# A change to a kernel

A Trainium2 kernel in Tile for eight cores. Each change is traced through the code before it is run; then its result is given, and at the end why.

## The inputs

From the reference program:

~~~python
kernel_name = 'mk_prb_d1_jaxref_r4_a6d52a'
~~~

The reference program's inputs, by name, type and shape, before any split over the cores:

~~~text
L0_attn_x: bfloat16 [1, 4096, 256]
L0_attn_Wq: bfloat16 [256, 256]
L0_attn_bq: bfloat16 [256]
L0_attn_Wk: bfloat16 [256, 256]
L0_attn_bk: bfloat16 [256]
L0_attn_Wv: bfloat16 [256, 256]
L0_attn_bv: bfloat16 [256]
L0_attn_Wo: bfloat16 [256, 256]
L0_attn_bo: bfloat16 [256]
L0_attn_gamma: bfloat16 [256]
L0_attn_beta: bfloat16 [256]
L0_attn_W1: bfloat16 [256, 1024]
L0_attn_b1: bfloat16 [1024]
L0_attn_W2: bfloat16 [1024, 256]
L0_attn_b2: bfloat16 [256]
L0_ffn_gate_w: bfloat16 [8, 256]
L0_ffn_gate_b: bfloat16 [8]
L0_ffn_up_w: bfloat16 [8, 816, 256]
L0_ffn_up_b: bfloat16 [8, 816]
L0_ffn_gp_w: bfloat16 [8, 816, 256]
L0_ffn_gp_b: bfloat16 [8, 816]
L0_ffn_down_w: bfloat16 [8, 256, 816]
L0_ffn_down_b: bfloat16 [8, 256]
~~~

## The kernel

This version passes the check below. Lines that stand in the diff are not repeated here, as marked.

~~~python
import concourse.bass as bass
from concourse import mybir
from concourse.dve_ops import TENSOR_MUL_SAT
FP = mybir.dt.float32
BF = mybir.dt.bfloat16
I32 = mybir.dt.int32
I16 = mybir.dt.int16
U32 = mybir.dt.uint32
ACT = mybir.ActivationFunctionType
ALU = mybir.AluOpType
AX = mybir.AxisListType
ENG = mybir.EngineType
NEG = -1e30
BIG = 3.0e38
def input_shard_spec():
    return {}
def kernel(tc, ins, outs):
    nc = tc.nc
    x = ins["L0_attn_x"][0]
    out = outs[0][0]
    D, T, E, F, FF = 256, 512, 8, 816, 1024
    scale = 32.0 ** -0.5
    why = "the core index is in range(8)"
# ... lines 24 to 34 stand in the diff
        lstart = nc.s_assert_within(pid_s * T - (pid_s > 0) * 64, 0, 4032, skip_runtime_bounds_check_because=why)
        rstart = nc.s_assert_within(pid_s * T + T - (pid_s > 6) * 64, 0, 4032, skip_runtime_bounds_check_because=why)
        nc.sync.dma_start(out=own[:], in_=x[bass.ds(pid_s * T, T), :].rearrange("(t p) d -> p t d", p=128))
# ... lines 38 to 168 stand in the diff
            for c0, c1 in ((0, 512), (512, 640)):
# ... lines 170 to 199 stand in the diff
        top = cp.tile([128, 4, 8], FP, name="top")
# ... lines 201 to 221 stand in the diff
        L = cp.tile([128, 2, 4, E], FP, name="L")
        i8 = iota8[:].broadcast_to([128, 4, E])
        for r in range(2):
            ir = idf[:, :, r:r + 1].broadcast_to([128, 4, E])
            nc.vector.tensor_tensor(out=M[:, r], in0=i8, in1=ir, op=ALU.is_equal)
            nc.vector.tensor_tensor(out=L[:, r], in0=i8, in1=ir, op=ALU.is_gt)
# ... lines 228 to 240 stand in the diff
        cnt = cp.tile([128, 2, E], I32, name="cnt")
        nc.vector.tensor_scalar(cnt[:, 0, :], p2[:, 0:E], 1.0, None, ALU.max)
        nc.vector.tensor_copy(cnt[:, 1, :], p2[:, E:2 * E])
        pos = cp.tile([128, 4, E], FP, name="pos")
        posl = cp.tile([128, 4, E], FP, name="posl")
        nc.vector.tensor_copy(pos[:], pos_ps)
        nc.vector.tensor_tensor(out=posl[:], in0=pos[:], in1=sel[:, 0], op=ALU.mult)
# ... lines 248 to 263 stand in the diff
                if et == ENG.PE:
                    eng.move_shape([eng.shape_register(8 + e)], [[(0, n)]])
                if et == ENG.Activation:
                    eng.move_shape([eng.shape_register(8 + e)], [[(1, n), (512, 7)]])
        def pe(ap, e):
            return ap.shape_from_register(nc.tensor.shape_register(e))
        def ac(ap, e):
            return ap.shape_from_register(nc.scalar.shape_register(e))
# ... lines 272 to 405 stand in the diff
            for c in range(4):
# ... lines 407 to 429 stand in the diff
~~~

## The check

Each version is built for the chip and then run in the instruction-level simulator with its race detector on. The run must end, and the outputs must be finite and agree with the reference within bounds. A version can fail by a data race, a semaphore race, a deadlock, NaN or inf, wrong values, a read of memory that it has not written, or a refusal by the build. The simulator fills memory that was never written with NaN and refuses most reads of bytes that still belong to an earlier tile. Tile gives a tile its slot at its first write; tiles of one tag take their slots in the order in which the code first writes them, while other ready work may be reordered; a deadlock over slots is found when the kernel is built. The race detector takes semaphore waits and drains, with what follows from them, as order. Queue order serves between TensorE's matmuls and transposes, except in the row-tile case below; on another engine it does not order a compute instruction's write after an earlier compute instruction's read, whatever the distance. It also counts as data races, when nothing orders them, two engines on one PSUM bank and 32-partition quadrant, reads included; two matmuls from different row tiles of one tiling mode into one bank and quadrant; and two Pool instructions in which different Q7 cores both read or both write the same 16 partitions, the cores being counted from each operand's start partition. A wait on an engine's compute instruction covers its earlier compute instructions. Most reads of SBUF or PSUM bytes last written under another tensor's name are refused, padding included.

## Change 1, to the kernel above

~~~diff
--- before.py
+++ after.py
@@ -24,11 +24,18 @@
     with tc.sbuf_pool(name="const", bufs=1) as cp, \
          tc.sbuf_pool(name="work", bufs=2) as wp, \
          tc.psum_pool(name="psS", bufs=2) as psS, \
+         tc.psum_pool(name="psA", bufs=2) as psA, \
          tc.psum_pool(name="psM", bufs=4) as psM:
-        def ps():
-            return psM.tile([128, 512], FP, name="mm", tag="mm")
-        def psb():
-            return psM.tile([128, 1024], BF, name="mmb", tag="mm")
+        def ps(pool=psM):
+            return pool.tile([128, 512], FP, name="mm", tag="mm")
+        def psb(pool=psM):
+            return pool.tile([128, 1024], BF, name="mmb", tag="mm")
+        ident = cp.tile([128, 128], BF, name="ident")
+        nc.gpsimd.memset(ident[:], 0.0)
+        nc.gpsimd.affine_select(out=ident[:], in_=ident[:], compare_op=ALU.not_equal, fill=1.0,
+                                base=0, pattern=[[-1, 128]], channel_multiplier=1)
+        mhalf = cp.tile([128, 8], FP, name="mhalf")
+        nc.gpsimd.memset(mhalf[:], -0.5)
         pid_s = nc.sync.partition_id()
         own = cp.tile([128, 4, D], BF, name="x_own")
         halo = cp.tile([128, D], BF, name="x_halo")
@@ -38,131 +45,130 @@
         nc.sync.dma_start(out=halo[0:64, :], in_=x[bass.ds(lstart, 64), :])
         nc.sync.dma_start(out=halo[64:128, :], in_=x[bass.ds(rstart, 64), :])
         W = {}
-        for n in ("Wk", "Wq", "Wv", "Wo"):
+        def load_w(n):
             W[n] = cp.tile([128, 2, D], BF, name=n)
             nc.sync.dma_start(out=W[n][:], in_=ins["L0_attn_" + n][:, :].rearrange("(k p) n -> p k n", p=128))
-        wq, wk, wv, wo = W["Wq"], W["Wk"], W["Wv"], W["Wo"]
+        for n in ("Wk", "Wq", "Wv"):
+            load_w(n)
         w1 = cp.tile([128, 2, FF], BF, name="w1")
         w2 = cp.tile([128, 8, D], BF, name="w2")
-        RQ, RK, RV, RG, RB, R1, RD, RGW, RGP = 0, 2, 4, 6, 8, 10, 18, 34, 50
-        brow = cp.tile([128, 128], BF, name="brow")
-        nc.gpsimd.memset(brow[:], 0.0)
-        def row(eng, at, n, src):
-            eng.dma_start(out=brow[at:at + n, :], in_=src)
         two = "(a b) -> a b"
-        row(nc.scalar, RQ, 2, ins["L0_attn_bq"][:].rearrange(two, b=128))
-        row(nc.scalar, RK, 2, ins["L0_attn_bk"][:].rearrange(two, b=128))
-        row(nc.scalar, RGW, 16, ins["L0_ffn_gate_w"][:, :].rearrange("e (k b) -> (e k) b", b=128))
-        row(nc.scalar, RV, 2, ins["L0_attn_bv"][:].rearrange(two, b=128))
-        row(nc.gpsimd, RG, 2, ins["L0_attn_gamma"][:].rearrange(two, b=128))
-        row(nc.gpsimd, RB, 2, ins["L0_attn_beta"][:].rearrange(two, b=128))
-        row(nc.gpsimd, R1, 8, ins["L0_attn_b1"][:].rearrange(two, b=128))
-        row(nc.gpsimd, RD, 16, ins["L0_ffn_down_b"][:, :].rearrange("e (k b) -> (e k) b", b=128))
-        gpb, upb = ins["L0_ffn_gp_b"], ins["L0_ffn_up_b"]
-        row(nc.gpsimd, RGP, 48, gpb[:, 0:768].rearrange("e (m b) -> e m b", b=128))
-        row(nc.gpsimd, RGP + 48, 8, gpb[:, 688:816])
-        ubr = cp.tile([128, F], BF, name="ubr")
-        nc.gpsimd.memset(ubr[:], 0.0)
-        nc.gpsimd.dma_start(out=ubr[0:E, :], in_=upb[:, :])
-        bc = cp.tile([128, 4, D], BF, name="bc")
-        for i, n in enumerate(("gamma", "beta", "b2", "bo")):
-            nc.gpsimd.dma_start(out=bc[:, i, :], in_=ins["L0_attn_" + n][None, :].broadcast_to([128, D]))
+        RQ, RK, RV, RGW, NA = 0, 2, 4, 6, 22
+        rowa = cp.tile([NA, 128], BF, name="rowa")
+        for at, n, src in ((RGW, 16, ins["L0_ffn_gate_w"][:, :].rearrange("e (k b) -> (e k) b", b=128)),
+                           (RK, 2, ins["L0_attn_bk"][:].rearrange(two, b=128)),
+                           (RQ, 2, ins["L0_attn_bq"][:].rearrange(two, b=128)),
+                           (RV, 2, ins["L0_attn_bv"][:].rearrange(two, b=128))):
+            nc.scalar.dma_start(out=rowa[at:at + n, :], in_=src)
         gbb = cp.tile([128, 1, E], BF, name="gbb")
         nc.scalar.dma_start(out=gbb[:, 0, :], in_=ins["L0_ffn_gate_b"][None, :].broadcast_to([128, E]))
         gT, uT, dT = [], [], []
+        dL = cp.tile([128, E, D], BF, name="dL")
         for e in range(E):
             g = cp.tile([128, 2, F], BF, name=f"gT{e}")
             u = cp.tile([128, 2, F], BF, name=f"uT{e}")
-            d = cp.tile([128, 7, D], BF, name=f"dT{e}")
+            d = cp.tile([128, 6, D], BF, name=f"dT{e}")
             nc.sync.dma_start_transpose(out=g[:], in_=ins["L0_ffn_gp_w"][e])
             nc.sync.dma_start_transpose(out=u[:], in_=ins["L0_ffn_up_w"][e])
-            nc.sync.dma_start_transpose(out=d[:, 0:6, :], in_=ins["L0_ffn_down_w"][e][:, 0:768])
-            nc.sync.dma_start_transpose(out=d[:, 6:7, :], in_=ins["L0_ffn_down_w"][e][:, 688:816])
-            nc.gpsimd.memset(d[0:80, 6, :], 0.0)
+            if e == 0:
+                load_w("Wo")
+                nc.sync.dma_start_transpose(out=dL[:].rearrange("p e d -> p (e d)").rearrange("p (o n) -> p o n", o=1),
+                                            in_=ins["L0_ffn_down_w"][:, :, 688:816].rearrange("e d f -> (e d) f"))
+            nc.sync.dma_start_transpose(out=d[:], in_=ins["L0_ffn_down_w"][e][:, 0:768])
             gT.append(g); uT.append(u); dT.append(d)
-            if e == 0:
+            if e == 1:
                 nc.sync.dma_start(out=w1[:], in_=ins["L0_attn_W1"][:, :].rearrange("(k p) n -> p k n", p=128))
                 nc.sync.dma_start(out=w2[:], in_=ins["L0_attn_W2"][:, :].rearrange("(k p) n -> p k n", p=128))
-        ident = cp.tile([128, 128], BF, name="ident")
-        nc.gpsimd.memset(ident[:], 0.0)
-        nc.gpsimd.affine_select(out=ident[:], in_=ident[:], compare_op=ALU.not_equal, fill=1.0,
-                                base=0, pattern=[[-1, 128]], channel_multiplier=1)
+        wq, wk, wv, wo = W["Wq"], W["Wk"], W["Wv"], W["Wo"]
+        def down_w(e, m, k):
+            return dT[e][:, m, k * 128:(k + 1) * 128] if m < 6 else dL[:, e, k * 128:(k + 1) * 128]
         ones = cp.tile([128, 128], BF, name="ones")
-        nc.gpsimd.memset(ones[:], 1.0)
+        nc.vector.memset(ones[:], 1.0)
         zero = cp.tile([128, 128], BF, name="zero")
-        nc.gpsimd.memset(zero[:], 0.0)
-        mhalf = cp.tile([128, 8], FP, name="mhalf")
-        nc.gpsimd.memset(mhalf[:], -0.5)
+        nc.vector.memset(zero[:], 0.0)
         tri = cp.tile([128, 128], BF, name="tri")
-        nc.gpsimd.memset(tri[:], 1.0)
-        nc.gpsimd.affine_select(out=tri[:], in_=tri[:], compare_op=ALU.is_ge, fill=0.0,
-                                base=0, pattern=[[1, 128]], channel_multiplier=-1)
+        nc.vector.memset(tri[:], 1.0)
         masks = cp.tile([128, 3, 256], BF, name="masks")
-        nc.gpsimd.memset(masks[:], 0.0)
+        nc.vector.memset(masks[:], 0.0)
+        tab = cp.tile([128, 9, 64], BF, name="tab")
+        nc.vector.memset(tab[:], 0.0)
+        nc.vector.memset(tab[:, 0, :], NEG)
+        nc.vector.memset(tab[:, 8, :], NEG)
+        last = cp.tile([128, 1], FP, name="last")
+        nc.vector.memset(last[:], 1.0)
+        nc.vector.memset(last[0:80, :], 0.0)
+        pid_v = nc.gpsimd.partition_id()
         for i in range(3):
             nc.gpsimd.affine_select(out=masks[:, i, :], in_=masks[:, i, :], compare_op=ALU.is_ge, fill=NEG,
                                     base=0, pattern=[[1, 256]], channel_multiplier=-1)
             nc.gpsimd.affine_select(out=masks[:, i, :], in_=masks[:, i, :], compare_op=ALU.is_ge, fill=NEG,
                                     base=128, pattern=[[-1, 256]], channel_multiplier=1)
-        tab = cp.tile([128, 9, 64], BF, name="tab")
-        nc.gpsimd.memset(tab[:], 0.0)
-        nc.gpsimd.memset(tab[:, 0, :], NEG)
-        nc.gpsimd.memset(tab[:, 8, :], NEG)
-        pid_v = nc.gpsimd.partition_id()
-        nc.gpsimd.tensor_tensor(out=masks[:, 0, 0:64], in0=masks[:, 0, 0:64],
-                                in1=tab[:, bass.ds(pid_v, 1), :], op=ALU.add)
-        nc.gpsimd.tensor_tensor(out=masks[:, 2, 192:256], in0=masks[:, 2, 192:256],
-                                in1=tab[:, bass.ds(pid_v + 1, 1), :], op=ALU.add)
-        iota = cp.tile([128, 1024], I16, name="iota")
-        nc.gpsimd.iota(iota[:], pattern=[[1, 1024]], base=0, channel_multiplier=0)
-        iota8 = cp.tile([128, 1, E], FP, name="iota8")
-        nc.gpsimd.iota(iota8[:], pattern=[[0, 1], [1, E]], base=0, channel_multiplier=0, allow_small_or_imprecise_dtypes=True)
-        iotap = cp.tile([128, 1], FP, name="iotap")
-        nc.gpsimd.iota(iotap[:], pattern=[[0, 1]], base=0, channel_multiplier=1, allow_small_or_imprecise_dtypes=True)
-        yT = []
-        for e in range(3):
-            yT.append(cp.tile([128, 2, 512], BF, name=f"yT{e}"))
-            nc.gpsimd.memset(yT[e][:], 0.0)
-        yT = [yT[e % 3] for e in range(E)]
+            if i == 0:
+                nc.gpsimd.tensor_tensor(out=masks[:, 0, 0:64], in0=masks[:, 0, 0:64],
+                                        in1=tab[:, bass.ds(pid_v, 1), :], op=ALU.add)
         def ln_stats(src, n, nm):
             st = wp.tile([128, n, 6], FP, name="st" + nm)
             mv = wp.tile([128, n, 2], FP, name="mv" + nm)
             for i in range(n):
                 nc.vector.bn_stats(out=st[:, i, :], in_=src(i))
+            for i in range(n):
                 nc.vector.bn_aggr(out=mv[:, i, :], in_=st[:, i, :])
             rs = wp.tile([128, n], FP, name="rs" + nm)
             nc.gpsimd.tensor_scalar(rs[:], mv[:, :, 1], 1e-5, None, ALU.add)
             nc.gpsimd.tensor_tensor(out=rs[:], in0=rs[:], in1=mhalf[:, 0:n], op=ALU.pow)
             return mv, rs
-        mv, rs = ln_stats(lambda i: own[:, i, :] if i < 4 else halo[:], 5, "1")
+        with tc.high_priority():
+            mv, rs = ln_stats(lambda i: own[:, i, :] if i < 4 else halo[:], 5, "1")
         xn = cp.tile([128, 5, D], BF, name="xn")
         for i in (4, 0, 1, 2, 3):
             src = own[:, i, :] if i < 4 else halo[:]
             nc.vector.tensor_scalar(xn[:, i, :], src, mv[:, i, 0:1], rs[:, i:i + 1], ALU.subtract, ALU.mult)
+        nc.gpsimd.tensor_tensor(out=masks[:, 2, 192:256], in0=masks[:, 2, 192:256],
+                                in1=tab[:, bass.ds(pid_v + 1, 1), :], op=ALU.add)
+        nc.gpsimd.affine_select(out=tri[:], in_=tri[:], compare_op=ALU.is_ge, fill=0.0,
+                                base=0, pattern=[[1, 128]], channel_multiplier=-1)
+        iota8 = cp.tile([128, 1, E], FP, name="iota8")
+        nc.gpsimd.iota(iota8[:], pattern=[[0, 1], [1, E]], base=0, channel_multiplier=0, allow_small_or_imprecise_dtypes=True)
+        iotap = cp.tile([128, 1], FP, name="iotap")
+        nc.gpsimd.iota(iotap[:], pattern=[[0, 1]], base=0, channel_multiplier=1, allow_small_or_imprecise_dtypes=True)
+        iota = cp.tile([128, 1024], I16, name="iota")
+        nc.gpsimd.iota(iota[:], pattern=[[1, 1024]], base=0, channel_multiplier=0)
         xT = cp.tile([128, 2, 512], BF, name="xT")
         for k in range(2):
-            p = psb()
+            p = psb(psA)
             for t in range(4):
                 nc.tensor.transpose(p[:, t * 128:(t + 1) * 128], own[:, t, k * 128:(k + 1) * 128], ident[:])
             nc.scalar.copy(xT[:, k, :], p[:, 0:512])
+        cola = cp.tile([128, NA], FP, name="cola")
+        colab = cp.tile([128, NA], BF, name="colab")
+        p = psb(psA)
+        nc.tensor.transpose(p[:, 0:NA], rowa[:], ident[0:NA, 0:NA])
+        nc.vector.tensor_copy(cola[:], p[:, 0:NA])
+        nc.vector.tensor_copy(colab[:], p[:, 0:NA])
+        qb = cp.tile([128, 2], FP, name="qb")
+        nc.vector.tensor_scalar(qb[:], cola[:, RQ:RQ + 2], scale, None, ALU.mult)
+        gwT = colab[:, RGW:RGW + 16].rearrange("p (e k) -> p k e", k=2)
+        pgate = ps(psA)
+        for t in range(4):
+            for k in range(2):
+                nc.tensor.matmul(pgate[:, t * E:(t + 1) * E], xT[:, k, t * 128:(t + 1) * 128], gwT[:, k, :],
+                                 start=k == 0, stop=k == 1)
+        for k in range(2):
+            nc.tensor.matmul(pgate[:, 32:40], ones[:], gwT[:, k, :], start=k == 0, stop=k == 1)
         xnT = cp.tile([128, 2, 640], BF, name="xnT")
         for k in range(2):
             p = psb()
+            for t in range(4):
+                nc.tensor.transpose(p[:, t * 128:(t + 1) * 128], xn[:, t, k * 128:(k + 1) * 128], ident[:])
             nc.tensor.transpose(p[:, 512:640], xn[:, 4, k * 128:(k + 1) * 128], ident[:])
-            for t in range(4):
-                nc.tensor.transpose(p[:, t * 128:(t + 1) * 128], xn[:, t, k * 128:(k + 1) * 128], ident[:])
-            nc.vector.tensor_copy(xnT[:, k, 64:576], p[:, 0:512])
-            nc.vector.tensor_copy(xnT[:, k, 0:64], p[:, 512:576])
-            nc.vector.tensor_copy(xnT[:, k, 576:640], p[:, 576:640])
-        bcol = cp.tile([128, 128], FP, name="bcol")
-        bcolb = cp.tile([128, 128], BF, name="bcolb")
-        p = psb()
-        nc.tensor.transpose(p[:, 0:128], brow[:], ident[:])
-        nc.vector.tensor_copy(bcol[:], p[:, 0:128])
-        nc.vector.tensor_copy(bcolb[:], p[:, 0:128])
-        def col(r):
-            return bcol[:, r:r + 1]
-        gwT = bcolb[:, RGW:RGW + 16].rearrange("p (e k) -> p k e", k=2)
+            if k == 0:
+                nc.vector.tensor_copy(xnT[:, k, 64:576], p[:, 0:512])
+                nc.vector.tensor_copy(xnT[:, k, 0:64], p[:, 512:576])
+                nc.vector.tensor_copy(xnT[:, k, 576:640], p[:, 576:640])
+            else:
+                nc.scalar.copy(xnT[:, k, 64:576], p[:, 0:512])
+                nc.scalar.copy(xnT[:, k, 0:64], p[:, 512:576])
+                nc.scalar.copy(xnT[:, k, 576:640], p[:, 576:640])
         qT = cp.tile([128, 2, 512], BF, name="qT")
         kT = cp.tile([128, 2, 640], BF, name="kT")
         for m in range(2):
@@ -170,30 +176,23 @@
                 p = ps()
                 for k in range(2):
                     nc.tensor.matmul(p[:, 0:c1 - c0], wk[:, k, m * 128:(m + 1) * 128], xnT[:, k, c0:c1], start=k == 0, stop=k == 1)
-                nc.scalar.activation(kT[:, m, c0:c1], p[:, 0:c1 - c0], ACT.Identity, bias=col(RK + m))
+                nc.scalar.activation(kT[:, m, c0:c1], p[:, 0:c1 - c0], ACT.Identity, bias=cola[:, RK + m:RK + m + 1])
             p = ps()
             for k in range(2):
                 nc.tensor.matmul(p[:], wq[:, k, m * 128:(m + 1) * 128], xnT[:, k, 64:576], start=k == 0, stop=k == 1)
-            nc.scalar.activation(qT[:, m, :], p[:], ACT.Identity, bias=col(RQ + m))
+            nc.scalar.activation(qT[:, m, :], p[:], ACT.Identity, bias=qb[:, m:m + 1], scale=scale)
         v = cp.tile([128, 5, 8, 33], BF, name="v")
-        nc.gpsimd.memset(v[:, :, :, 32:33], 1.0)
+        nc.vector.memset(v[:, :, :, 32:33], 1.0)
         for j in range(5):
             p = ps()
             for k in range(2):
                 nc.tensor.matmul(p[:, 0:D], xnT[:, k, j * 128:(j + 1) * 128], wv[:, k, :], start=k == 0, stop=k == 1)
-            nc.vector.tensor_copy(v[:, j, :, 0:32], p[:, 0:D].rearrange("p (h d) -> p h d", h=8))
+            nc.scalar.copy(v[:, j, :, 0:32], p[:, 0:D].rearrange("p (h d) -> p h d", h=8))
         lg = cp.tile([128, 4, E], FP, name="lg")
-        p = ps()
-        for t in range(4):
-            for k in range(2):
-                nc.tensor.matmul(p[:, t * E:(t + 1) * E], xT[:, k, t * 128:(t + 1) * 128], gwT[:, k, :],
-                                 start=k == 0, stop=k == 1)
-        for k in range(2):
-            nc.tensor.matmul(p[:, 32:40], ones[:], gwT[:, k, :], start=k == 0, stop=k == 1)
         G = cp.tile([128, 1, E], FP, name="G")
-        nc.vector.tensor_copy(G[:, 0, :], p[:, 32:40])
+        nc.vector.tensor_copy(G[:, 0, :], pgate[:, 32:40])
         nc.vector.tensor_tensor(out=lg[:], in0=G[:].broadcast_to([128, 4, E]), in1=mv[:, 0:4, 0:1].broadcast_to([128, 4, E]), op=ALU.mult)
-        nc.vector.tensor_tensor(out=lg[:], in0=p[:, 0:32].rearrange("p (t e) -> p t e", t=4), in1=lg[:], op=ALU.subtract)
+        nc.vector.tensor_tensor(out=lg[:], in0=pgate[:, 0:32].rearrange("p (t e) -> p t e", t=4), in1=lg[:], op=ALU.subtract)
         rs3 = rs[:].rearrange("p (t o) -> p t o", o=1)[:, 0:4, :]
         nc.vector.tensor_tensor(out=lg[:], in0=lg[:], in1=rs3.broadcast_to([128, 4, E]), op=ALU.mult)
         nc.vector.tensor_tensor(out=lg[:], in0=lg[:], in1=gbb[:].broadcast_to([128, 4, E]), op=ALU.add)
@@ -201,21 +200,8 @@
         idx = cp.tile([128, 4, 8], U32, name="idx")
         for t in range(4):
             nc.vector.max(out=top[:, t, :], in_=lg[:, t, :])
+        for t in range(4):
             nc.vector.max_index(idx[:, t, :], top[:, t, :], lg[:, t, :])
-        ex = cp.tile([128, 4, E], FP, name="ex")
-        nc.vector.tensor_tensor(out=ex[:], in0=top[:], in1=top[:, :, 0:1].broadcast_to([128, 4, E]), op=ALU.subtract)
-        nc.scalar.activation(ex[:], ex[:], ACT.Exp)
-        Z = cp.tile([128, 4], FP, name="Z")
-        nc.vector.tensor_reduce(out=Z[:], in_=ex[:], axis=AX.X, op=ALU.add)
-        nc.vector.scalar_tensor_tensor(Z[:], Z[:], 1e-20, ex[:, :, 0], ALU.mult, ALU.add)
-        nc.vector.tensor_tensor(out=Z[:], in0=Z[:], in1=ex[:, :, 1], op=ALU.add)
-        nc.vector.reciprocal(Z[:], Z[:])
-        meta = cp.tile([128, 2, 4, 3], BF, name="meta")
-        for r in range(2):
-            for t in range(4):
-                nc.gpsimd.memset(meta[:, r, t, 0:1], 128.0 * t)
-            nc.gpsimd.tensor_copy(meta[:, r, :, 1], iotap[:].broadcast_to([128, 4]))
-            nc.vector.tensor_tensor(out=meta[:, r, :, 2], in0=ex[:, :, r], in1=Z[:], op=ALU.mult)
         idf = cp.tile([128, 4, 2], FP, name="idf")
         nc.vector.tensor_copy(idf[:], idx[:, :, 0:2])
         M = cp.tile([128, 2, 4, E], FP, name="M")
@@ -228,13 +214,13 @@
         sel = cp.tile([128, 2, 4, E], BF, name="sel")
         nc.vector.tensor_tensor(out=sel[:, 0], in0=M[:, 0], in1=M[:, 1], op=ALU.add)
         nc.vector.tensor_tensor(out=sel[:, 1], in0=L[:, 0], in1=L[:, 1], op=ALU.add)
-        p = ps()
+        p = ps(psA)
         pos_ps = p[:, 0:32].rearrange("p (t e) -> p t e", t=4)
         nc.tensor.matmul(p[:, 0:32], tri[:], sel[:, 0].rearrange("p t e -> p (t e)"), start=True, stop=False, skip_group_check=True)
         for s in range(1, 4):
             nc.tensor.matmul(p[:, s * E:32], ones[:], sel[:, 0, 0:4 - s].rearrange("p t e -> p (t e)"),
                              start=False, stop=s == 3, skip_group_check=True)
-        p2 = ps()
+        p2 = ps(psA)
         for r in range(2):
             for t in range(4):
                 nc.tensor.matmul(p2[:, r * E:(r + 1) * E], ones[:], sel[:, r, t, :], start=t == 0, stop=t == 3)
@@ -248,16 +234,40 @@
         nc.vector.tensor_scalar(posl[:], posl[:], -1.0, None, ALU.add)
         offb = p2[:, E:2 * E].rearrange("p (o e) -> p o e", o=1).broadcast_to([128, 4, E])
         nc.vector.tensor_tensor(out=pos[:], in0=offb, in1=pos[:], op=ALU.add)
-        gp = cp.tile([128, 2, 4], FP, name="gp")
-        for r in range(2):
-            nc.vector.tensor_tensor(out=M[:, r], in0=M[:, r], in1=pos[:], op=ALU.mult)
-            nc.vector.tensor_reduce(out=gp[:, r], in_=M[:, r], axis=AX.X, op=ALU.add)
-        nc.vector.tensor_scalar(gp[:], gp[:], -1.0, None, ALU.add)
+        RG, RB, R1, RD, RGP, NB = 0, 2, 4, 12, 28, 84
+        rowb = cp.tile([NB, 128], BF, name="rowb")
+        gpb, upb = ins["L0_ffn_gp_b"], ins["L0_ffn_up_b"]
+        for at, n, src in ((RGP, 48, gpb[:, 0:768].rearrange("e (m b) -> e m b", b=128)),
+                           (RGP + 48, 8, gpb[:, 688:816]),
+                           (RD, 16, ins["L0_ffn_down_b"][:, :].rearrange("e (k b) -> (e k) b", b=128)),
+                           (R1, 8, ins["L0_attn_b1"][:].rearrange(two, b=128)),
+                           (RG, 2, ins["L0_attn_gamma"][:].rearrange(two, b=128)),
+                           (RB, 2, ins["L0_attn_beta"][:].rearrange(two, b=128))):
+            nc.gpsimd.dma_start(out=rowb[at:at + n, :], in_=src)
+        ubr = cp.tile([128, F], BF, name="ubr")
+        nc.vector.memset(ubr[:], 0.0)
+        nc.gpsimd.dma_start(out=ubr[0:E, :], in_=upb[:, :])
+        bc = cp.tile([128, 4, D], BF, name="bc")
+        for i, n in ((3, "bo"), (1, "beta"), (2, "b2"), (0, "gamma")):
+            nc.gpsimd.dma_start(out=bc[:, i, :], in_=ins["L0_attn_" + n][None, :].broadcast_to([128, D]))
+        yT = []
+        for e in range(2):
+            yT.append(cp.tile([128, 2, 512], BF, name=f"yT{e}"))
+            nc.vector.memset(yT[e][:], 0.0)
+        yT = [yT[e % 2] for e in range(E)]
+        colb = cp.tile([128, NB], FP, name="colb")
+        p = psb(psA)
+        nc.tensor.transpose(p[:, 0:NB], rowb[:], ident[0:NB, 0:NB])
+        nc.vector.tensor_copy(colb[:], p[:, 0:NB])
+        nc.vector.memset(colb[0:80, RGP + 48:RGP + 56], 0.0)
+        def col(r):
+            return colb[:, r:r + 1]
         hints = "an expert gets at most one slot per token"
-        offs = [nc.values_load(cnt[0:1, 1, e:e + 1], engines=[ENG.Pool], min_val=0, max_val=1024,
-                               skip_runtime_bounds_check_because=hints) for e in range(E)]
-        for eng, et in ((nc.tensor, ENG.PE), (nc.scalar, ENG.Activation), (nc.vector, ENG.DVE)):
-            for e in range(E):
+        offs = {}
+        def extents(e):
+            offs[e] = nc.values_load(cnt[0:1, 1, e:e + 1], engines=[ENG.Pool], min_val=0, max_val=1024,
+                                     skip_runtime_bounds_check_because=hints)
+            for eng, et in ((nc.tensor, ENG.PE), (nc.scalar, ENG.Activation), (nc.vector, ENG.DVE)):
                 n = nc.values_load(cnt[0:1, 0, e:e + 1], engines=[et], min_val=1, max_val=512,
                                    skip_runtime_bounds_check_because=hints)
                 eng.move_shape([eng.shape_register(e)], [[(1, n)]])
@@ -272,134 +282,201 @@
         def dv(ap, e):
             return ap.shape_from_register(nc.vector.shape_register(e))
         bow = cp.tile([128, D], FP, name="bow")
-        p = ps()
-        for k in range(2):
-            nc.tensor.matmul(p[:, 0:D], bcolb[:, RV + k:RV + k + 1].broadcast_to([128, 128]), wo[:, k, :], start=k == 0, stop=k == 1)
-        nc.vector.tensor_tensor(out=bow[:], in0=p[:, 0:D], in1=bc[:, 3, :], op=ALU.add)
-        nc.gpsimd.tensor_tensor(out=bc[:, 2, :], in0=bc[:, 2, :], in1=bc[:, 1, :], op=ALU.add)
         res = cp.tile([128, 4, D], FP, name="res")
         xres = cp.tile([128, 4, D], FP, name="xres")
-        for t in range(4):
-            nc.gpsimd.tensor_tensor(out=res[:, t, :], in0=xn[:, t, :], in1=bow[:], op=ALU.add)
-            nc.gpsimd.tensor_tensor(out=xres[:, t, :], in0=own[:, t, :], in1=bc[:, 2, :], op=ALU.add)
-        x1pre = cp.tile([128, 4, D], FP, name="x1pre")
+        def residuals():
+            p = ps(psA)
+            for k in range(2):
+                nc.tensor.matmul(p[:, 0:D], colab[:, RV + k:RV + k + 1].broadcast_to([128, 128]), wo[:, k, :], start=k == 0, stop=k == 1)
+            nc.vector.tensor_tensor(out=bow[:], in0=p[:, 0:D], in1=bc[:, 3, :], op=ALU.add)
+            nc.gpsimd.tensor_tensor(out=bc[:, 2, :], in0=bc[:, 2, :], in1=bc[:, 1, :], op=ALU.add)
+            for t in range(4):
+                nc.gpsimd.tensor_tensor(out=res[:, t, :], in0=xn[:, t, :], in1=bow[:], op=ALU.add)
+            for t in range(4):
+                nc.gpsimd.tensor_tensor(out=xres[:, t, :], in0=own[:, t, :], in1=bc[:, 2, :], op=ALU.add)
         z = cp.tile([128, 4, D], BF, name="z")
-        for t in range(4):
+        P, PT, oo = {}, {}, {}
+        def scores(t, bp):
             mi = 0 if t == 0 else (2 if t == 3 else 1)
-            P = wp.tile([128, 8, 256], BF, name="P")
-            mx = wp.tile([128, 2, 4], FP, name="mx")
-            for bp in range(2):
-                S = psS.tile([128, 2, 512], FP, name="S")
+            if bp == 0:
+                P[t] = wp.tile([128, 8, 256], BF, name="P")
+            mx = wp.tile([128, 2, 2], FP, name="mx")
+            S = []
+            for b in range(2):
+                S.append(psS.tile([128, 2, 256], FP, name="S"))
+                nc.tensor.matmul(S[b][:], ident[:], masks[:, mi:mi + 1, :].broadcast_to([128, 2, 256]), start=True, stop=False,
+                                 skip_group_check=True)
+            for o in range(2):
                 for b in range(2):
-                    nc.tensor.matmul(S[:, b, :], ident[:], masks[:, mi:mi + 1, :].broadcast_to([128, 2, 256]), start=True, stop=False,
+                    r = 32 * (2 * bp + b)
+                    nc.tensor.matmul(S[b][:, o, :], qT[r:r + 32, o, t * 128:(t + 1) * 128],
+                                     kT[r:r + 32, o, t * 128:t * 128 + 256], start=False, stop=True,
                                      skip_group_check=True)
+            for b in range(2):
+                nc.vector.tensor_reduce(out=mx[:, b, :], in_=S[b][:], axis=AX.X, op=ALU.max, negate=True)
                 for o in range(2):
-                    for b in range(2):
-                        r = 32 * (2 * bp + b)
-                        nc.tensor.matmul(S[:, b, o * 256:(o + 1) * 256], qT[r:r + 32, o, t * 128:(t + 1) * 128],
-                                         kT[r:r + 32, o, t * 128:t * 128 + 256], start=False, stop=True,
-                                         skip_group_check=True)
-                nc.vector.tensor_reduce(out=mx[:, bp, :], in_=S[:].rearrange("p b (o n) -> p (b o) n", o=2), axis=AX.X, op=ALU.max)
-                nc.vector.tensor_scalar(mx[:, bp, :], mx[:, bp, :], -scale, None, ALU.mult)
-                for b in range(2):
-                    for o in range(2):
-                        nc.scalar.activation(P[:, o * 4 + 2 * bp + b, :], S[:, b, o * 256:(o + 1) * 256], ACT.Exp,
-                                             bias=mx[:, bp, b * 2 + o:b * 2 + o + 1], scale=scale)
-            PT = wp.tile([128, 2, 8, 128], BF, name="PT")
+                    nc.scalar.activation(P[t][:, o * 4 + 2 * bp + b, :], S[b][:, o, :], ACT.Exp, bias=mx[:, b, o:o + 1])
+        def flip(t):
+            PT[t] = wp.tile([128, 2, 8, 128], BF, name="PT")
             for kt in range(2):
-                p = psb()
+                p = psb(psA)
                 for h in range(8):
-                    nc.tensor.transpose(p[:, h * 128:(h + 1) * 128], P[:, h, kt * 128:(kt + 1) * 128], ident[:])
-                nc.vector.tensor_copy(PT[:, kt, :, :], p[:].rearrange("p (h q) -> p h q", h=8))
-            O = ps()
+                    nc.tensor.transpose(p[:, h * 128:(h + 1) * 128], P[t][:, h, kt * 128:(kt + 1) * 128], ident[:])
+                nc.vector.tensor_copy(PT[t][:, kt, :, :], p[:].rearrange("p (h q) -> p h q", h=8))
+        def pv(t):
+            O = ps(psA)
             for h in range(8):
                 for kt in range(2):
-                    nc.tensor.matmul(O[:, h * 33:(h + 1) * 33], PT[:, kt, h, :], v[:, t + kt, h, :],
+                    nc.tensor.matmul(O[:, h * 33:(h + 1) * 33], PT[t][:, kt, h, :], v[:, t + kt, h, :],
                                      start=kt == 0, stop=kt == 1)
             Ov = O[:, 0:264].rearrange("p (h d) -> p h d", h=8)
             rc = wp.tile([128, 8, 1], FP, name="rc")
             nc.vector.reciprocal(rc[:], Ov[:, :, 32:33])
-            o = wp.tile([128, 8, 32], BF, name="o")
-            nc.vector.tensor_tensor(out=o[:], in0=Ov[:, :, 0:32], in1=rc[:].broadcast_to([128, 8, 32]), op=ALU.mult)
+            oo[t] = wp.tile([128, 8, 32], BF, name="o")
+            nc.vector.tensor_tensor(out=oo[t][:], in0=Ov[:, :, 0:32], in1=rc[:].broadcast_to([128, 8, 32]), op=ALU.mult)
+        def proj(t):
             oT = wp.tile([128, 2, 128], BF, name="oT")
-            p = psb()
-            of = o[:].rearrange("p h d -> p (h d)")
+            p = psb(psA)
+            of = oo[t][:].rearrange("p h d -> p (h d)")
             for k in range(2):
                 nc.tensor.transpose(p[:, k * 128:(k + 1) * 128], of[:, k * 128:(k + 1) * 128], ident[:])
             nc.vector.tensor_copy(oT[:], p[:, 0:256].rearrange("p (k q) -> p k q", k=2))
-            p = ps()
+            p = ps(psA)
             for k in range(2):
                 nc.tensor.matmul(p[:, 0:D], oT[:, k, :], wo[:, k, :], start=k == 0, stop=k == 1)
-            nc.vector.tensor_tensor(out=x1pre[:, t, :], in0=p[:, 0:D], in1=res[:, t, :], op=ALU.add)
-            mv2, rs2 = ln_stats(lambda i: x1pre[:, t, :], 1, "2")
-            nc.vector.tensor_scalar(z[:, t, :], x1pre[:, t, :], mv2[:, 0, 0:1], rs2[:, 0:1], ALU.subtract, ALU.mult)
+            x1pre = wp.tile([128, D], FP, name="x1pre")
+            nc.vector.tensor_tensor(out=x1pre[:], in0=p[:, 0:D], in1=res[:, t, :], op=ALU.add)
+            mv2, rs2 = ln_stats(lambda i: x1pre[:], 1, "2")
+            nc.vector.tensor_scalar(z[:, t, :], x1pre[:], mv2[:, 0, 0:1], rs2[:, 0:1], ALU.subtract, ALU.mult)
             x1 = wp.tile([128, D], FP, name="x1")
             nc.gpsimd.tensor_tensor(out=x1[:], in0=z[:, t, :], in1=bc[:, 0, :], op=ALU.mult)
             nc.gpsimd.tensor_tensor(out=xres[:, t, :], in0=x1[:], in1=xres[:, t, :], op=ALU.add)
         x1T = cp.tile([128, 2, 512], BF, name="x1T", tag="xT")
-        for k in range(2):
-            p = psb()
+        hT = cp.tile([128, 8, 512], BF, name="hT")
+        def ffn_in(k):
+            p = psb(psA)
             for t in range(4):
                 nc.tensor.transpose(p[:, t * 128:(t + 1) * 128], z[:, t, k * 128:(k + 1) * 128], ident[:])
             nc.vector.tensor_scalar(x1T[:, k, :], p[:, 0:512], col(RG + k), col(RB + k), ALU.mult, ALU.add)
-        hT = cp.tile([128, 8, 512], BF, name="hT")
-        for m in range(8):
-            p = ps()
+        def ffn_up(m):
+            p = psS.tile([128, 512], FP, name="S")
             for k in range(2):
                 nc.tensor.matmul(p[:], w1[:, k, m * 128:(m + 1) * 128], x1T[:, k, :], start=k == 0, stop=k == 1)
             nc.scalar.activation(hT[:, m, :], p[:], ACT.Gelu, bias=col(R1 + m))
-        for t in range(4):
-            p = ps()
+        def ffn_down(t):
+            p = ps(psA)
             for k in range(8):
                 nc.tensor.matmul(p[:, 0:D], hT[:, k, t * 128:(t + 1) * 128], w2[:, k, :], start=k == 0, stop=k == 7)
             nc.vector.tensor_tensor(out=xres[:, t, :], in0=p[:, 0:D], in1=xres[:, t, :], op=ALU.add)
         Yp = cp.tile([128, 2, 1536], BF, name="Yp")
-        for e in range(E):
+        xg, hh = {}, {}
+        def gather(e):
+            extents(e)
             Pe = wp.tile([128, 4, 512], BF, name="Pe")
             for t in range(4):
                 nc.vector.tensor_scalar(dv(Pe[:, t, :], e), dv(iota[:, 0:512], e), posl[:, t, e:e + 1], None, ALU.is_equal)
-            xg = wp.tile([128, 2, 512], BF, name="xg")
+            xg[e] = wp.tile([128, 2, 512], BF, name="xg")
             for k in range(2):
                 p = ps()
                 for t in range(4):
                     nc.tensor.matmul(pe(p[:], e), xn[:, t, k * 128:(k + 1) * 128], pe(Pe[:, t, :], e), start=t == 0, stop=t == 3)
-                nc.scalar.activation(ac(xg[:, k, :], e), ac(p[:], e), ACT.Copy)
-            hh = wp.tile([128, 7, 512], BF, name="hh")
-            for m in range(7):
-                c0 = m * 128 if m < 6 else 688
-                pg, pu = ps(), ps()
-                for k in range(2):
-                    nc.tensor.matmul(pe(pg[:], e), gT[e][:, k, c0:c0 + 128], pe(xg[:, k, :], e), start=k == 0, stop=k == 1)
-                gs = wp.tile([128, 512], BF, name="gs", bufs=3)
-                r = RGP + (e * 6 + m if m < 6 else 48 + e)
-                nc.scalar.activation(ac(gs[:], e), ac(pg[:], e), ACT.Identity, bias=col(r))
-                nc.tensor.matmul(pe(pu[:], e), ubr[:, c0:c0 + 128], pe(ident[:, e:e + 1].broadcast_to([128, 512]), 8 + e) if False else
-                                 ident[:, e:e + 1].broadcast_to([128, 512]).shape_from_register(nc.tensor.shape_register(8 + e)), start=True, stop=False)
-                for k in range(2):
-                    nc.tensor.matmul(pe(pu[:], e), uT[e][:, k, c0:c0 + 128], pe(xg[:, k, :], e), start=False, stop=k == 1)
-                nc.vector.custom_op(TENSOR_MUL_SAT, out=dv(hh[:, m, :], e), in0=dv(pu[:], e), in1=dv(gs[:], e), s0=BIG, s1=-BIG)
-            nc.scalar.activation(ac(hh[:], 8 + e), ac(hh[:], 8 + e), ACT.Silu)
+                nc.scalar.activation(ac(xg[e][:, k, :], e), ac(p[:], e), ACT.Copy)
+            hh[e] = wp.tile([128, 7, 512], BF, name="hh")
+        def glu(e, m):
+            c0 = m * 128 if m < 6 else 688
+            pg, pu = ps(), ps()
+            for k in range(2):
+                nc.tensor.matmul(pe(pg[:], e), gT[e][:, k, c0:c0 + 128], pe(xg[e][:, k, :], e), start=k == 0, stop=k == 1)
+            gs = wp.tile([128, 512], BF, name="gs", bufs=3)
+            if m < 6:
+                nc.scalar.activation(ac(gs[:], e), ac(pg[:], e), ACT.Identity, bias=col(RGP + e * 6 + m))
+            else:
+                nc.scalar.activation(ac(gs[:], e), ac(pg[:], e), ACT.Identity, bias=col(RGP + 48 + e), scale=last[:])
+            nc.tensor.matmul(pe(pu[:], e), ubr[:, c0:c0 + 128],
+                             ident[:, e:e + 1].broadcast_to([128, 512]).shape_from_register(nc.tensor.shape_register(8 + e)),
+                             start=True, stop=False)
+            for k in range(2):
+                nc.tensor.matmul(pe(pu[:], e), uT[e][:, k, c0:c0 + 128], pe(xg[e][:, k, :], e), start=False, stop=k == 1)
+            nc.vector.custom_op(TENSOR_MUL_SAT, out=dv(hh[e][:, m, :], e), in0=dv(pu[:], e), in1=dv(gs[:], e), s0=BIG, s1=-BIG)
+        def silu(e):
+            nc.scalar.activation(ac(hh[e][:], 8 + e), ac(hh[e][:], 8 + e), ACT.Silu)
+        def down(e):
             for k in range(2):
                 p = ps()
                 for m in range(7):
-                    nc.tensor.matmul(pe(p[:], e), dT[e][:, m, k * 128:(k + 1) * 128], pe(hh[:, m, :], e), start=m == 0, stop=m == 6)
+                    nc.tensor.matmul(pe(p[:], e), down_w(e, m, k), pe(hh[e][:, m, :], e), start=m == 0, stop=m == 6)
                 nc.vector.tensor_scalar(dv(yT[e][:, k, :], e), dv(p[:], e), col(RD + 2 * e + k), None, ALU.add)
             nc.gpsimd.tensor_copy(Yp[:, :, bass.ds(offs[e], 512)], yT[e][:])
-        pm = ps()
-        nc.tensor.matmul(pm[:, 0:32], zero[:], ident[:, 0:32], start=True, stop=False, skip_group_check=True)
-        for r in range(2):
-            for t in range(4):
-                P2 = wp.tile([128, 1024], BF, name="P2", tag="Pe")
-                nc.vector.tensor_scalar(P2[:], iota[:], gp[:, r, t:t + 1], None, ALU.is_equal)
-                for c in range(8):
-                    nc.tensor.matmul(pm[:, c * 4:c * 4 + 3], P2[:, c * 128:(c + 1) * 128], meta[:, r, t, :],
-                                     start=False, stop=(r, t) == (1, 3), skip_group_check=True)
+        meta = cp.tile([128, 2, 4, 3], BF, name="meta")
+        gp = cp.tile([128, 2, 4], FP, name="gp")
         ms = cp.tile([128, 8, 4], FP, name="ms")
-        nc.vector.tensor_copy(ms[:, :, 0:3], pm[:, 0:32].rearrange("p (c f) -> p c f", c=8)[:, :, 0:3])
-        nc.vector.tensor_tensor(out=ms[:, :, 3], in0=ms[:, :, 0], in1=ms[:, :, 1], op=ALU.add)
-        C = cp.tile([128, 8, 512], BF, name="C", tag="hT")
-        for c in range(8):
-            nc.vector.tensor_scalar(C[:, c, :], iota[:, 0:512], ms[:, c, 3:4], ms[:, c, 2:3], ALU.is_equal, ALU.mult)
+        C = []
+        def weights():
+            ex = cp.tile([128, 4, E], FP, name="ex")
+            nc.vector.tensor_tensor(out=ex[:], in0=top[:], in1=top[:, :, 0:1].broadcast_to([128, 4, E]), op=ALU.subtract)
+            nc.scalar.activation(ex[:], ex[:], ACT.Exp)
+            Z = cp.tile([128, 4], FP, name="Z")
+            nc.vector.tensor_reduce(out=Z[:], in_=ex[:], axis=AX.X, op=ALU.add)
+            nc.vector.scalar_tensor_tensor(Z[:], Z[:], 1e-20, ex[:, :, 0], ALU.mult, ALU.add)
+            nc.vector.tensor_tensor(out=Z[:], in0=Z[:], in1=ex[:, :, 1], op=ALU.add)
+            nc.vector.reciprocal(Z[:], Z[:])
+            for t in range(4):
+                nc.vector.memset(meta[:, :, t, 0:1], 128.0 * t)
+            for r in range(2):
+                nc.vector.tensor_copy(meta[:, r, :, 1], iotap[:].broadcast_to([128, 4]))
+                nc.vector.tensor_tensor(out=meta[:, r, :, 2], in0=ex[:, :, r], in1=Z[:], op=ALU.mult)
+            for r in range(2):
+                nc.vector.tensor_tensor(out=M[:, r], in0=M[:, r], in1=pos[:], op=ALU.mult)
+                nc.vector.tensor_reduce(out=gp[:, r], in_=M[:, r], axis=AX.X, op=ALU.add)
+            nc.vector.tensor_scalar(gp[:], gp[:], -1.0, None, ALU.add)
+        pm = {}
+        def slots(i):
+            if i == 0:
+                pm[0] = ps(psA)
+                nc.tensor.matmul(pm[0][:, 0:32], zero[:], ident[:, 0:32], start=True, stop=False, skip_group_check=True)
+            r, t = i // 4, i % 4
+            P2 = wp.tile([128, 1024], BF, name="P2", tag="Pe")
+            nc.vector.tensor_scalar(P2[:], iota[:], gp[:, r, t:t + 1], None, ALU.is_equal)
+            for c in range(8):
+                nc.tensor.matmul(pm[0][:, c * 4:c * 4 + 3], P2[:, c * 128:(c + 1) * 128], meta[:, r, t, :],
+                                 start=False, stop=i == 7, skip_group_check=True)
+            if i == 7:
+                nc.vector.tensor_copy(ms[:, :, 0:3], pm[0][:, 0:32].rearrange("p (c f) -> p c f", c=8)[:, :, 0:3])
+                nc.vector.tensor_tensor(out=ms[:, :, 3], in0=ms[:, :, 0], in1=ms[:, :, 1], op=ALU.add)
+        def spread(c):
+            if c % 4 == 0:
+                C.append(wp.tile([128, 4, 512], BF, name="C", tag="P"))
+            nc.vector.tensor_scalar(C[c // 4][:, c % 4, :], iota[:, 0:512], ms[:, c, 3:4], ms[:, c, 2:3], ALU.is_equal, ALU.mult)
+        def seq(*steps):
+            return list(steps)
+        def merge(a, b):
+            na, nb = len(a), len(b)
+            i = j = 0
+            while i < na or j < nb:
+                if j >= nb or (i < na and i * nb <= j * na):
+                    a[i](); i += 1
+                else:
+                    b[j](); j += 1
+        def expert_in(e):
+            return [lambda: gather(e)] + [lambda m=m: glu(e, m) for m in range(7)]
+        with tc.manual_schedule(engines={ENG.PE, ENG.Activation, ENG.DVE}):
+            scores(0, 0)
+            scores(0, 1)
+            residuals()
+            merge([lambda: scores(1, 0), lambda: flip(0), lambda: scores(1, 1), lambda: pv(0), lambda: proj(0),
+                   lambda: scores(2, 0), lambda: flip(1), lambda: weights(), lambda: pv(1), lambda: proj(1)],
+                  expert_in(0) + expert_in(1))
+            merge([lambda: scores(2, 1), lambda: flip(2), lambda: pv(2), lambda: proj(2)],
+                  [lambda: silu(0), lambda: silu(1), lambda: gather(2), lambda: down(0), lambda: glu(2, 0), lambda: glu(2, 1), lambda: down(1)])
+            merge([lambda: scores(3, 0), lambda: scores(3, 1), lambda: flip(3), lambda: pv(3), lambda: proj(3)],
+                  [lambda m=m: glu(2, m) for m in range(2, 7)] + expert_in(3))
+            merge([lambda: silu(2), lambda: silu(3), lambda: gather(4), lambda: down(2)] + expert_in(4)[1:] + [lambda: down(3)],
+                  [lambda k=k: ffn_in(k) for k in range(2)] + [lambda m=m: ffn_up(m) for m in range(8)])
+            merge([lambda: silu(4)] + expert_in(5) + [lambda: down(4), lambda: silu(5)],
+                  [lambda t=t: ffn_down(t) for t in range(4)] + [lambda i=i: slots(i) for i in range(8)])
+            merge(expert_in(6) + [lambda: down(5), lambda: silu(6)] + expert_in(7) + [lambda: down(6), lambda: silu(7)],
+                  [lambda c=c: spread(c) for c in range(8)])
+            down(7)
         yn = [cp.tile([128, 4, D], BF, name="yna", tag="qT"), cp.tile([128, 4, D], BF, name="ynb", tag="z")]
         for h in range(2):
             p = psb()
@@ -407,23 +484,23 @@
                 for k in range(2):
                     nc.tensor.transpose(p[:, (c * 2 + k) * 128:(c * 2 + k + 1) * 128],
                                         Yp[:, k, (h * 4 + c) * 128:(h * 4 + c + 1) * 128], ident[:])
-            pv = p[:].rearrange("p (c d) -> p c d", c=4)
+            pvw = p[:].rearrange("p (c d) -> p c d", c=4)
             if h == 0:
-                nc.vector.tensor_copy(yn[0][:], pv)
+                nc.vector.tensor_copy(yn[0][:], pvw)
             else:
-                nc.scalar.copy(yn[1][:], pv)
+                nc.scalar.copy(yn[1][:], pvw)
         fin = cp.tile([128, 4, D], BF, name="fin")
         for t in range(4):
             p = ps()
             for c in range(8):
-                nc.tensor.matmul(p[:, 0:D], C[:, c, t * 128:(t + 1) * 128], yn[c // 4][:, c % 4, :], start=c == 0, stop=c == 7)
+                nc.tensor.matmul(p[:, 0:D], C[c // 4][:, c % 4, t * 128:(t + 1) * 128], yn[c // 4][:, c % 4, :], start=c == 0, stop=c == 7)
             nc.vector.tensor_tensor(out=fin[:, t, :], in0=p[:, 0:D], in1=xres[:, t, :], op=ALU.add)
-        every = [cp.tile([128, 8, D], BF, name=f"every{t}", tag=g) for t, g in enumerate(("w1", "w2", "res", "x1pre"))]
-        with tc.collective(replica_groups=[list(range(8))], shared_outs=[v[:] for v in every], sems=1) as cc:
-            (recv,) = cc.sems
-            for t in range(4):
-                cc.remote_dma_broadcast_einops(every[t][:], fin[:, t, :], remote_sem=recv, repeat="R p f -> S p R f")
-            cc.wait_inc(recv, 64, acquire=[v[:] for v in every])
+        every = [wp.tile([128, 8, D], BF, name=f"every{t}", tag="PT") for t in range(2)] + \
+                [cp.tile([128, 8, D], BF, name=f"every{t}", tag=g) for t, g in ((2, "w1"), (3, "w2"))]
         ov = out[:, :].rearrange("(r t p) d -> t p r d", t=4, p=128)
-        for t in range(4):
-            nc.sync.dma_start(out=ov[t], in_=every[t][:])
+        with tc.collective(replica_groups=[list(range(8))], shared_outs=[a[:] for a in every], sems=4) as cc:
+            for t in range(4):
+                cc.remote_dma_broadcast_einops(every[t][:], fin[:, t, :], remote_sem=cc.sems[t], repeat="R p f -> S p R f")
+            for t in range(4):
+                cc.wait_inc(cc.sems[t], 16, acquire=[every[t][:]])
+                nc.sync.dma_start(out=ov[t], in_=every[t][:])
~~~

### Trace

1. Hunks in order.
- Pools: adds `psA` (bufs=2); `ps`/`psb` take a pool; `ident`, `mhalf` move up.
- Loads: `Wo` moves into the expert loop; `brow` splits into `rowa` (22 rows) and later `rowb` (84 rows); `dT` shrinks to 6 blocks; a joint `dL` holds block 6.
- Constants: most memsets move to VectorE; `last` is added; `tab`, masks, iotas are reordered.
- LN, xT, gate, xnT: `pgate` in `psA`; some copies go to ScalarE; q is scaled through `qb`.
- Routing: the softmax block moves to `weights()`; `pos`/`p2` use `psA`.
- `rowb`, `ubr`, `bc` load later; `yT` has two tiles; `extents(e)` runs per expert.
- Attention, FFN and experts become functions merged under `manual_schedule`.
- Tail: `C` under tag P, `every` under tags PT, w1, w2; four receive semaphores.

2. PSUM space. Old `S` [128,2,512] fp32 was 4096 B, two banks, times 2, plus 4 in `psM`: 8. New `S` [128,2,256] is 2048 B: 2 + `psA` 2 + `psM` 4 = 8. It fits exactly.

3. SBUF. Const: gT, uT 26112 B each, d 24576, dL 4096, w1/w2 8192, hT 8192, Yp 6144, and the rest give about 154500. Work is about 24900 × 2 plus three `gs` at 1024: about 53000. The total is near 207500 of about 212800. Against the passing version, dL + dT equals the old dT; one `yT` (2048) goes, and const `x1pre` (4096) becomes two work buffers of 1024. The new total is smaller, so space closes.

4. `rowa`/`rowb` are not memset. Is every row written? `rowa`: 0-1, 2-3, 4-5, 6-21 = 22. `rowb`: 0-1, 2-3, 4-11, 12-27, 28-75, 76-83 = 84. All are. The transposes use `ident[0:NA, 0:NA]` and `ident[0:NB, 0:NB]`, bf16 into a bf16 tile, with even counts 22 and 84, as the Trainium skill's page on PSUM wants for two-byte transposes. Closed.

5. Block 6 of the experts. Its columns 688..815 repeat 688..767 in partitions 0..79. Formerly the down weights were zeroed there. Now `last[0:80]` is 0 and `colb[0:80, RGP + 48:RGP + 56]` is 0, so gs = 0·pg + 0 = 0, the product is 0, Silu(0) = 0, and dL contributes 0. A [128,1] scale is a legal activation operand. dL: the source "(e d) f" merges since e steps 256·816; 2048 rows × 128 columns land as [128,1,2048], and `dL[:, e, k * 128:...]` selects the right d. Closed.

6. Scaling. `qT = scale·p + scale·bq`, so scores arrive scaled; Exp takes no scale; the bias is the negated max by `negate=True`. The mask stays −1e30 and still exponentiates to 0. `mx[:, b, :]` is [128,2], matching `S[b][:]` reduced over 256. Values agree.

7. Scores and row tiles. Could two row tiles meet in one bank? For bp=0, S[0] takes r=0 and S[1] r=32; for bp=1, 64 and 96. Both `o` trips write S[b] from the same r. The tiles are separate banks. The next call's mask matmul reuses a bank only after the ScalarE reads of the earlier tile, which waited on PE. DVE reads S[1] while ACT reads S[0]: different banks. No conflict.

8. `psA` slots: xT0, xT1, cola, pgate, pos p, p2, colb p. p2 needs pgate freed: its last read is the `lg` subtract, earlier in code. colb p needs pos p freed: copied to `pos` before. residuals' p needs p2 freed: its last read is `offb`, before. In the schedule `pm[0]` lives from slots(0) to slots(7); list b puts all `ffn_down` before, and the interleaved expert steps use `psM` only. No cycle.

9. Work slots under merge.
- P: P2 is first written in scores(2,0), after flip(0); P3 in scores(3,0), after flip(1); C[0], C[1] take P2's and P3's slots after flip(3).
- PT: flip(2) follows pv(0), flip(3) follows pv(1).
- hh: the `tile()` call is in gather, but the first write is in glu(e,0). glu(2,0) follows down(0); glu(3,0) follows down(1); glu(4,0) follows down(2); glu(5,0) follows down(3); glu(6,0) follows down(4); glu(7,0) follows down(5). gather(2) before down(0) therefore does not block.
- xg: gather(2) follows glu(0,6); gather(7) follows glu(5,6).
- Pe and P2: each step writes and consumes its own tile.
- S in `ffn_up`: after scores(3,1). No deadlock is found.

10. Data order in the merges. ffn_in transposes all of z; proj(3) sits in the previous merge. ffn_down reads all hT; ffn_up(7) sits in the previous merge. spread needs `ms`, set in slots(7), one merge before. slots need `meta` and `gp` from weights() in the first long merge. `M` is overwritten there, after `sel` read it; `posl` read the old `pos`. residuals precedes proj(0). Closed.

11. `yT` with two tiles: down(2) writes yT[0] after the Pool copy of down(0), a tracked hazard. Stale columns beyond n come from expert e−2; the next copy overwrites them, since down runs 0..7 in order at growing offsets. The last expert's tail lies beyond 1024, inside Yp's 1536. Values stay right.

12. `extents(e)` loads offsets and counts before their use, on each engine, and sets `shape_register(e)` and `(8 + e)` ahead of the gather's uses in the same manually ordered queues. `cnt` is written earlier. Each column read through a shape register is within the n written by the same register. How the builder treats these loads inside `manual_schedule` is not printed.

13. Pool work. `masks` and `tri` are zeroed or filled on VectorE, then selected on Pool; `tab` is ready before its add. All Pool operands start at partition 0, so the cores match. `mhalf` is written before `ln_stats`.

14. Reused const tags: x1T over xT (last read by pgate), yna over qT, ynb over z, every[2] and every[3] over w1 and w2, each 4096 B as before. every[0] and every[1] are 4096 B, equal to PT. Byte sizes match and first writes follow last reads.

15. Tail. Previously one semaphore counted 64 for four broadcasts, hence 16 per broadcast. Now each broadcast has `cc.sems[t]` and `wait_inc(cc.sems[t], 16, ...)`: a wait can be met only by its own increments. The output DMA follows the acquire of the same `every[t]`. All sends precede the waits, so no core blocks a peer. A plain DMA inside the collective block is new; nothing printed forbids it.

16. Weighing. No fault is established. The riskiest new access is the first write of hh[2] under the hand-set order, closed by `lambda: down(0)` standing before `lambda: glu(2, 0)`. What remains is builder behaviour around manual scheduling and the output DMAs within the collective. The forecast is a pass.

Verdict before the run: it passes the check (chance of passing: 75 in 100).

### Result

The version passed the check.

## Why change 1 passed

A near version deadlocked:

~~~text
concourse.bass_interp.DeadlockException: Deadlock detected!
Tile hh_1434 (needed by I-1448, InstCustomDveAnt from kernel.py::400) is waiting for a slot of tag 'hh' (without tag= or offset=, a tile's tag is its name) of pool 'work' (bufs=2); all of that tag's slots are held by hh_1006, hh_1237.
Tile mm_1478 (needed by I-1483, InstMatmult from kernel.py::395) is waiting for a slot of tag 'mm' (without tag= or offset=, a tile's tag is its name) of pool 'psM' (bufs=4); all of that tag's slots are held by mm_1440, mm_1454, mm_1468, mm_1477.
[cut]
~~~

From that version to this one:

~~~diff
--- before.py
+++ after.py
@@ -460,21 +460,22 @@
         def expert_in(e):
             return [lambda: gather(e)] + [lambda m=m: glu(e, m) for m in range(7)]
-        scores(0, 0)
-        scores(0, 1)
-        residuals()
-        merge([lambda: scores(1, 0), lambda: flip(0), lambda: scores(1, 1), lambda: pv(0), lambda: proj(0),
-               lambda: scores(2, 0), lambda: flip(1), lambda: weights(), lambda: pv(1), lambda: proj(1)],
-              expert_in(0) + expert_in(1))
-        merge([lambda: scores(2, 1), lambda: flip(2), lambda: pv(2), lambda: proj(2)],
-              [lambda: silu(0), lambda: silu(1), lambda: gather(2), lambda: down(0), lambda: glu(2, 0), lambda: glu(2, 1), lambda: down(1)])
-        merge([lambda: scores(3, 0), lambda: scores(3, 1), lambda: flip(3), lambda: pv(3), lambda: proj(3)],
-              [lambda m=m: glu(2, m) for m in range(2, 7)] + expert_in(3))
-        merge([lambda: silu(2), lambda: silu(3)] + expert_in(4) + [lambda: down(2), lambda: down(3)],
-              [lambda k=k: ffn_in(k) for k in range(2)] + [lambda m=m: ffn_up(m) for m in range(8)])
-        merge([lambda: silu(4)] + expert_in(5) + [lambda: down(4), lambda: silu(5)],
-              [lambda t=t: ffn_down(t) for t in range(4)] + [lambda i=i: slots(i) for i in range(8)])
-        merge(expert_in(6) + [lambda: down(5), lambda: silu(6)] + expert_in(7) + [lambda: down(6), lambda: silu(7)],
-              [lambda c=c: spread(c) for c in range(8)])
-        down(7)
+        with tc.manual_schedule(engines={ENG.PE, ENG.Activation, ENG.DVE}):
+            scores(0, 0)
+            scores(0, 1)
+            residuals()
+            merge([lambda: scores(1, 0), lambda: flip(0), lambda: scores(1, 1), lambda: pv(0), lambda: proj(0),
+                   lambda: scores(2, 0), lambda: flip(1), lambda: weights(), lambda: pv(1), lambda: proj(1)],
+                  expert_in(0) + expert_in(1))
+            merge([lambda: scores(2, 1), lambda: flip(2), lambda: pv(2), lambda: proj(2)],
+                  [lambda: silu(0), lambda: silu(1), lambda: gather(2), lambda: down(0), lambda: glu(2, 0), lambda: glu(2, 1), lambda: down(1)])
+            merge([lambda: scores(3, 0), lambda: scores(3, 1), lambda: flip(3), lambda: pv(3), lambda: proj(3)],
+                  [lambda m=m: glu(2, m) for m in range(2, 7)] + expert_in(3))
+            merge([lambda: silu(2), lambda: silu(3), lambda: gather(4), lambda: down(2)] + expert_in(4)[1:] + [lambda: down(3)],
+                  [lambda k=k: ffn_in(k) for k in range(2)] + [lambda m=m: ffn_up(m) for m in range(8)])
+            merge([lambda: silu(4)] + expert_in(5) + [lambda: down(4), lambda: silu(5)],
+                  [lambda t=t: ffn_down(t) for t in range(4)] + [lambda i=i: slots(i) for i in range(8)])
+            merge(expert_in(6) + [lambda: down(5), lambda: silu(6)] + expert_in(7) + [lambda: down(6), lambda: silu(7)],
+                  [lambda c=c: spread(c) for c in range(8)])
+            down(7)
         yn = [cp.tile([128, 4, D], BF, name="yna", tag="qT"), cp.tile([128, 4, D], BF, name="ynb", tag="z")]
         for h in range(2):
~~~

The riskiest place is the two-slot tag `hh` around expert 4. `hh[2]` and `hh[3]` fill it, and the first write of `hh[4]` is the `custom_op` of `glu(4, 0)`. Only `down(2)` ends the reads of `hh[2]`. The passing code has `lambda: gather(4), lambda: down(2)] + expert_in(4)[1:]`, so `down(2)` comes first.

The near version had `expert_in(4) + [lambda: down(2), lambda: down(3)]`. Its message says `hh_1434`, needed by an `InstCustomDveAnt`, waits on slots held by `hh_1006` and `hh_1237`; by code order these are `hh[4]`, `hh[2]` and `hh[3]`, since the first writes of `hh[2]` and `hh[3]` stand after `down(0)` and `down(1)`, which free their slots. The second half is tag `mm`: all four `psM` slots are held and `mm_1478` waits. The holders are likely expert 4's gate and up products, which cannot drain while the custom op waits. The tiles of `down(2)` stand later in that tag, so they can never be written.

The deciding rule is the check's: tiles of one tag are first written in code order, so a release must not need a later tile of a full tag whose holders cannot drain before that release. The same diff also adds `tc.manual_schedule(...)`; which edit suffices alone is not run. The near version gave no program, so no chip was reached.

The trace in hindsight. Step 9 decided it: it separates the `tile()` call from the first write and states "glu(4,0) follows down(2)", exactly the order missing from the near version. It checked `hh`, `xg`, `P` and `PT` but never traced the four `psM` slots, the message's other half.

Step 15: "All sends precede the waits, so no core blocks a peer" gives a false reason. `cc.wait_inc` here executes nothing and holds no engine; later accesses of the acquired buffers wait. Its count of 16 is right: eight senders adding 2 each.

The byte and row counts recompute correctly. Step 12 left the builder's treatment of register loads under `manual_schedule` open, and step 15 the output DMA inside the collective; the pass settles both for the build and simulator only.

To carry over. When expert steps are interleaved by hand, check for each full tag that the step releasing a slot stands before the next first write, and that the releasing step needs no later tile of another full tag, such as the shared PSUM one, whose holders cannot drain before that release.
